# A change to a kernel

A Trainium2 kernel in raw Bass. Each change is traced through the code before it is run; then its result is given, and at the end why.

## The reference

~~~python
import numpy as np
import jax
import jax.numpy as jnp
def _softmax(x, axis=-1):
    return jax.nn.softmax(x, axis=axis)
def _gelu(x):
    return jax.nn.gelu(x, approximate=True)
def _silu(x):
    return jax.nn.silu(x)
def _sigmoid(x):
    return jax.nn.sigmoid(x)
def _layernorm(x, axis=-1, eps=1e-05):
    m = jnp.mean(x, axis=axis, keepdims=True)
    v = jnp.var(x, axis=axis, keepdims=True)
    return (x - m) / jnp.sqrt(v + eps)
def _scatter_add(tgt, idx, src, axis=0):
    return tgt.at[idx].add(src)
def _segment_sum(src, seg, n):
    return jax.ops.segment_sum(src, seg, n)
kernel_name = 'mk_adj_ffn_d1_adj_r2_cdc6bc'
def setup_inputs(seed: int=0):
    np.random.seed(seed)
    _w = jnp.asarray
    def _rec_inputs():
        import jax
        import jax.numpy as jnp
        _gk = jax.random.key(seed)
        x = -0.0005207 + 1.001 * jax.random.normal(jax.random.fold_in(_gk, 1), (8, 1024, 128), jnp.float32)
        _a = jax.random.bernoulli(jax.random.fold_in(_gk, 2), 0.00390625, (1024, 1024))
        _a = jnp.logical_or(_a, jnp.swapaxes(_a, -1, -2))
        _a = jnp.logical_or(_a, jnp.eye(1024, dtype=bool))
        adj = _a.astype(jnp.int32)
        return (x, adj)
    x, adj = _rec_inputs()
    def _L0_gnn_setup():
        import jax, jax.numpy as jnp
        import numpy as np
        import math
        CHUNK = 128
        NUM_HEADS = 4
        EPS = 1e-05
        key = jax.random.key(seed)
        ks = jax.random.split(key, 12)
        B, N, F = (4, 1024, 128)
        x = jax.random.normal(ks[0], (B, N, F), dtype=jnp.float32)
        adj_matrix = jax.random.randint(ks[1], (N, N), 0, 2, dtype=jnp.int32)
        s = 1.0 / math.sqrt(F)
        Wq = jax.random.normal(ks[2], (F, F), dtype=jnp.float32) * s
        bq = jnp.zeros((F,), dtype=jnp.float32)
        Wk = jax.random.normal(ks[3], (F, F), dtype=jnp.float32) * s
        bk = jnp.zeros((F,), dtype=jnp.float32)
        Wv = jax.random.normal(ks[4], (F, F), dtype=jnp.float32) * s
        bv = jnp.zeros((F,), dtype=jnp.float32)
        Wo = jax.random.normal(ks[5], (F, F), dtype=jnp.float32) * s
        bo = jnp.zeros((F,), dtype=jnp.float32)
        gamma = jnp.ones((F,), dtype=jnp.float32)
        beta = jnp.zeros((F,), dtype=jnp.float32)
        return {'x': x, 'adj_matrix': adj_matrix, 'Wq': Wq, 'bq': bq, 'Wk': Wk, 'bk': bk, 'Wv': Wv, 'bv': bv, 'Wo': Wo, 'bo': bo, 'gamma': gamma, 'beta': beta}
    _L0_gnn_all = _L0_gnn_setup()
    _L0_gnn_in = {k: v for k, v in _L0_gnn_all.items() if k in ('Wq', 'bq', 'Wk', 'bk', 'Wv', 'bv', 'Wo', 'bo', 'gamma', 'beta')}
    del _L0_gnn_all
    def _L0_ffn_setup():
        import jax, jax.numpy as jnp
        import numpy as np
        B, T, D, H, E = (16, 2048, 128, 256, 8)
        key = jax.random.key(seed)
        ks = jax.random.split(key, 5)
        x = jax.random.normal(ks[0], (B, T, D), dtype=jnp.float32)
        gate_w = jax.random.normal(ks[1], (D, E), dtype=jnp.float32) * 0.02
        gate_b = jnp.zeros((E,), dtype=jnp.float32)
        W1 = jax.random.normal(ks[2], (E, D, H), dtype=jnp.float32) * 0.02
        b1 = jnp.zeros((E, H), dtype=jnp.float32)
        W2 = jax.random.normal(ks[3], (E, H, D), dtype=jnp.float32) * 0.02
        b2 = jnp.zeros((E, D), dtype=jnp.float32)
        return {'x': x, 'gate_w': gate_w, 'gate_b': gate_b, 'W1': W1, 'b1': b1, 'W2': W2, 'b2': b2}
    _L0_ffn_all = _L0_ffn_setup()
    _L0_ffn_in = {k: v for k, v in _L0_ffn_all.items() if k in ('gate_w', 'gate_b', 'W1', 'b1', 'W2', 'b2')}
    del _L0_ffn_all
    return {'x': x, 'adj': adj, 'L0_gnn_Wq': _L0_gnn_in['Wq'], 'L0_gnn_bq': _L0_gnn_in['bq'], 'L0_gnn_Wk': _L0_gnn_in['Wk'], 'L0_gnn_bk': _L0_gnn_in['bk'], 'L0_gnn_Wv': _L0_gnn_in['Wv'], 'L0_gnn_bv': _L0_gnn_in['bv'], 'L0_gnn_Wo': _L0_gnn_in['Wo'], 'L0_gnn_bo': _L0_gnn_in['bo'], 'L0_gnn_gamma': _L0_gnn_in['gamma'], 'L0_gnn_beta': _L0_gnn_in['beta'], 'L0_ffn_gate_w': _L0_ffn_in['gate_w'], 'L0_ffn_gate_b': _L0_ffn_in['gate_b'], 'L0_ffn_W1': _L0_ffn_in['W1'], 'L0_ffn_b1': _L0_ffn_in['b1'], 'L0_ffn_W2': _L0_ffn_in['W2'], 'L0_ffn_b2': _L0_ffn_in['b2']}
def reference(x, adj, L0_gnn_Wq, L0_gnn_bq, L0_gnn_Wk, L0_gnn_bk, L0_gnn_Wv, L0_gnn_bv, L0_gnn_Wo, L0_gnn_bo, L0_gnn_gamma, L0_gnn_beta, L0_ffn_gate_w, L0_ffn_gate_b, L0_ffn_W1, L0_ffn_b1, L0_ffn_W2, L0_ffn_b2):
    import jax
    import jax.numpy as jnp
    def _L0_gnn_ref(x, adj_matrix, Wq, bq, Wk, bk, Wv, bv, Wo, bo, gamma, beta):
        import jax, jax.numpy as jnp
        import numpy as np
        import math
        CHUNK = 128
        NUM_HEADS = 4
        EPS = 1e-05
        B, N, Fin = x.shape
        H = NUM_HEADS
        Dout = Wq.shape[0]
        Dh = Dout // H
        Nc = N // CHUNK
        q = (x @ Wq.T + bq).reshape(B, N, H, Dh).transpose(0, 2, 1, 3)
        k = (x @ Wk.T + bk).reshape(B, N, H, Dh).transpose(0, 2, 1, 3)
        v = (x @ Wv.T + bv).reshape(B, N, H, Dh).transpose(0, 2, 1, 3)
        kc = k.reshape(B, H, Nc, CHUNK, Dh)
        vc = v.reshape(B, H, Nc, CHUNK, Dh)
        scores = jnp.einsum('bhnd,bhjcd->bhnjc', q, kc) / jnp.sqrt(jnp.asarray(Dh, dtype=q.dtype))
        scores = jnp.clip(scores, -10.0, 10.0)
        mask = adj_matrix.reshape(N, Nc, CHUNK)[None, None]
        scores = jnp.where(mask == 0, jnp.asarray(-10.0, scores.dtype), scores)
        attn = jax.nn.softmax(scores, axis=-1)
        ctx = jnp.einsum('bhnjc,bhjcd->bhnd', attn, vc)
        ctx = ctx.transpose(0, 2, 1, 3).reshape(B, N, Dout)
        out = ctx @ Wo.T + bo
        out = out + x
        mu = jnp.mean(out, axis=-1, keepdims=True)
        var = jnp.mean(jnp.square(out - mu), axis=-1, keepdims=True)
        out = (out - mu) * jax.lax.rsqrt(var + EPS) * gamma + beta
        return out
    def _L0_ffn_ref(x, gate_w, gate_b, W1, b1, W2, b2):
        import jax, jax.numpy as jnp
        import numpy as np
        B, T, D, H, E = (16, 2048, 128, 256, 8)
        Bb, Tt, Dd = x.shape
        Ee = gate_w.shape[1]
        xf = x.reshape(-1, Dd)
        N = xf.shape[0]
        logits = xf @ gate_w + gate_b
        probs = jax.nn.softmax(logits, axis=-1)
        top2_vals, top2_idx = jax.lax.top_k(probs, 2)
        cw = jnp.zeros((N, Ee), dtype=xf.dtype).at[jnp.arange(N)[:, None], top2_idx].add(top2_vals)
        def step(acc, params):
            w1, bb1, w2, bb2, we = params
            h = jax.nn.gelu(xf @ w1 + bb1, approximate=False)
            y = h @ w2 + bb2
            return (acc + we[:, None] * y, None)
        out, _ = jax.lax.scan(step, jnp.zeros_like(xf), (W1, b1, W2, b2, cw.T))
        return out.reshape(Bb, Tt, Dd)
    x = x + _L0_gnn_ref(_layernorm(x, axis=-1), adj, L0_gnn_Wq, L0_gnn_bq, L0_gnn_Wk, L0_gnn_bk, L0_gnn_Wv, L0_gnn_bv, L0_gnn_Wo, L0_gnn_bo, L0_gnn_gamma, L0_gnn_beta)
    x = x + _L0_ffn_ref(_layernorm(x, axis=-1), L0_ffn_gate_w, L0_ffn_gate_b, L0_ffn_W1, L0_ffn_b1, L0_ffn_W2, L0_ffn_b2)
    return x
_drawn_inputs = setup_inputs
def setup_inputs(seed=0):
    import zlib
    import numpy as np
    out = dict(_drawn_inputs(seed))
    spreads = {'L0_gnn_bq': (0.0, 0.573),
     'L0_gnn_bk': (0.0, 0.8),
     'L0_gnn_bv': (0.0, 0.1),
     'L0_gnn_bo': (0.0, 0.332),
     'L0_gnn_gamma': (1.0, 0.2),
     'L0_gnn_beta': (0.0, 0.1),
     'L0_ffn_gate_b': (0.0, 0.798),
     'L0_ffn_b1': (0.0, 0.8),
     'L0_ffn_b2': (0.0, 0.603)}
    factors = {'L0_ffn_gate_w': 4.645, 'L0_ffn_W1': 8.0, 'L0_ffn_W2': 8.0}
    for name, (base, spread) in spreads.items():
        noise = np.random.default_rng([zlib.crc32(name.encode()), seed]).standard_normal(out[name].shape)
        drawn = base * np.exp(spread * noise) if base else spread * noise
        out[name] = jnp.asarray(drawn.astype(out[name].dtype))
    for name, factor in factors.items():
        out[name] = (out[name] * factor).astype(out[name].dtype)
    return out
~~~

## The kernel

This version passes the check below. Parts that the changes do not touch are left out, as marked.

~~~python
from contextlib import ExitStack
import concourse.bass as bass
from concourse import mybir
ALU = mybir.AluOpType
ACT = mybir.ActivationFunctionType
AX = mybir.AxisListType
F32 = mybir.dt.float32
F16 = mybir.dt.float16
BF16 = mybir.dt.bfloat16
I32 = mybir.dt.int32
U32 = mybir.dt.uint32
P = 128
# ... lines 13 to 17 left out
NEWTON = 3
STAT_STEPS = 7 + 3 * NEWTON
def gnn_moe(nc, x, adj, Wq, bq, Wk, bk, Wv, bv, Wo, bo, gamma, beta, gate_w, gate_b, W1, b1, W2, b2, out):
    NB, N, D = x.shape
    T = N // P
    HEADS, DH = 4, 32
    E, _, HID = W1.shape
    KH = HID // P
    HALF = N // 2
# ... lines 27 to 37 stand in the diff
    ROW = D + 5
    RSTD, SHIFT, SHARES, TOKEN = D, D + 1, D + 2, D + 4
    BLOCKS = NB * N // P + PAIRS - 1
    SET = 2 * T
    GATED = (range(0, 1), range(1, 3), range(3, 5), range(5, 7), range(7, 8))
    SETS = len(GATED)
    AHEAD = 8
    assert D == P and HEADS * DH == D and N == 1024 and HALF == 512 and KH == 2 and E == 8
    QSCALE = float(DH) ** -0.5
    SCORE = QKSCALE * QKSCALE
    ctx = ExitStack()
    with ctx:
        def sb(name, shape, dt):
            return ctx.enter_context(nc.sbuf_tensor(name, shape, dt))
        def sem(name):
            return ctx.enter_context(nc.semaphore(name))
        ident = sb("ident", [P, P], F32)
        identb = sb("identb", [P, P], BF16)
# ... lines 56 to 64 left out
        bo_parts = sb("bo_parts", [1, 2, P], F16)
        bo_sum = sb("bo_sum", [1, P], F32)
        ones_row = sb("ones_row", [1, P], F16)
        unscale = sb("unscale", [2, P], F16)
        bv_total = sb("bv_total", [P, 1], F32)
        wqkv_hi = sb("wqkv_hi", [P, 3, P], F16)
        wqkv_lo = sb("wqkv_lo", [P, 3, P], F16)
# ... lines 72 to 77 left out
        ctx_sb = sb("ctx_sb", [P, RING, HALF], F32)
        adj_raw = [x1[:, NB - 4 + t, 0:N].bitcast(I32) for t in range(4)] + \
            [ctx_sb[:, 2 * t:2 * t + 2, :].rearrange("p r n -> p (r n)").bitcast(I32) for t in range(T - 4)]
        xn = sb("xn", [P, 3, T, P], F32)
        xT_hi = sb("xT_hi", [P, 2, HALF], F16)
        xT_lo = sb("xT_lo", [P, 2, HALF], F16)
        qk_hi = sb("qk_hi", [P, 4, HALF], F16)
        qk_lo = sb("qk_lo", [P, 4, HALF], F16)
        stack_mem = sb("stack_mem", [P, 2 * HEADS * N + 2 * T * P], F32)
        qstack, kstack = [stack_mem[:, HEADS * N * i:HEADS * N * (i + 1)].bitcast(F16)
                          .rearrange("p (a h n) -> p a h n", a=2, h=HEADS) for i in range(2)]
        v_sb = stack_mem[:, 2 * HEADS * N:].rearrange("p (a t d) -> p a t d", a=2, t=T)
        gather = sb("gather", [P, 2, GROUP, DH], F32)
        w_mem = [sb(f"w{1 + i // KH}_{i % KH}", [P, E * P], F32) for i in range(2 * KH)]
        prob_ring = sb("prob_ring", [P, 2 * HEADS * HALF + HALF // 2], F32)
        w1_raw, w2_k = w_mem[0:KH], w_mem[KH:2 * KH]
        def prob_at(s, u):
            r = s % 4
            part = w_mem[2 * r + u][:, :] if r < 2 else prob_ring[:, (2 * (r - 2) + u) * 2 * HALF:(2 * (r - 2) + u + 1) * 2 * HALF]
            return part.rearrange("p (h n) -> p h n", h=2)
# ... lines 98 to 105 stand in the diff
        vec_raw = ctxT[0:E * KH + 3, 0, 0:P]
        res = sb("res", [P, 2, TH, P], F32)
        wqkvo_raw = res[:, 0, :, :]
        stats = sb("stats", [P, 4 * T, 6], F32)
        mean, shift, msq, var_e, rstd = [
            sb(name, [P, NB * T], F32) for name in ("mean", "shift", "msq", "var_e", "rstd")]
        shift2 = sb("shift2", [P, 2, TH], F32)
        stats2 = sb("stats2", [P, TH, 6], F32)
        moments2 = sb("moments2", [P, 2, TH, 2], F32)
# ... lines 115 to 118 left out
        def take(*dims):
# ... lines 120 to 122 left out
            first = sum(taken)
# ... lines 124 to 140 left out
        region, before, amount, offset, start, column, steps = [take(1) for _ in range(7)]
# ... lines 142 to 147 left out
        valid_rows = take(P)[0:1, :].bitcast(F16).rearrange("p (c n) -> p c n", c=2)
# ... lines 149 to 153 left out
        b2_split = xn[0:E, 0, 1, :].bitcast(F16).rearrange("p (i d) -> p i d", i=2)
        b2_ring = ctxT[0:2, :, :].rearrange("p a n -> p (a n)").bitcast(F16).rearrange("p (r n) -> p r n", r=AHEAD)
        blk = ctx_sb[:, :, :].rearrange("p r n -> p (r n)")[:, 0:AHEAD * ROW].rearrange("p (r c) -> p r c", c=ROW)
        blk_x2 = ctx_sb[:, :, :].rearrange("p r n -> p (r n)")[:, AHEAD * ROW:AHEAD * (ROW + P)].rearrange("p (r d) -> p r d", r=AHEAD)
# ... lines 158 to 163 left out
        score_ps = ctx.enter_context(nc.psum_tensor("score_ps", [P, 4, HALF], F32))
        sum_ps = ctx.enter_context(nc.psum_tensor("sum_ps", [P, 2, HALF], F32))
        side_ps = ctx.enter_context(nc.psum_tensor("side_ps", [P, 2, HALF], F32))
        den_ps = side_ps[:, 1, 0:HALF // 2]
        qk_dram = nc.dram_tensor("qk_dram", (4, P, N), F16, kind="Internal").ap()
        b2_dram = nc.dram_tensor("b2_dram", (2, E * E, 2 * P), F16, kind="Internal").ap()
# ... lines 170 to 174 left out
        consts_ready = sem("consts_ready")
# ... lines 176 to 206 left out
        den_added = sem("den_added")
        ctx_copied = sem("ctx_copied")
        rinv_ready = sem("rinv_ready")
        rspread_ready = sem("rspread_ready")
        scaled_ready = sem("scaled_ready")
        chunk_added = sem("chunk_added")
        tail_step = sem("tail_step")
# ... lines 214 to 252 left out
        rows_begun = sem("rows_begun")
        blk_turned = sem("blk_turned")
        blk_hi_ready = sem("blk_hi_ready")
        blk_lo_ready = sem("blk_lo_ready")
        z_done = sem("z_done")
        gelu_done = sem("gelu_done")
        y_done = sem("y_done")
        half_done = sem("half_done")
        target_ready = sem("target_ready")
# ... lines 262 to 267 stand in the diff
        TABLE_OPS = 29
        BATCHES = (range(0, 1), range(1, NB - 4), range(NB - 4, NB))
        def wait(eng, s, value):
            if not isinstance(value, int) or value > 0:
                eng.wait_ge(s, value)
        def batches(body):
            for b in range(NB):
                body(b)
        out_rows = out.rearrange("b n d -> (b n) d")
        def from_all(v, b, t):
# ... lines 278 to 280 left out
        def x1_rows(first, end=None):
# ... lines 282 to 285 left out
        def _(sp):
# ... lines 287 to 295 left out
                sp.dma_start(vec_raw[E * KH + i:E * KH + i + 1, :], v.rearrange("(o d) -> o d", o=1)).then_inc(w_loaded, 16)
            load_x(1)
            adj_v = adj.rearrange("(t p) k -> p t k", t=T)
            for t in range(T):
                sp.dma_start(adj_raw[t], adj_v[:, t, :]).then_inc(adj_loaded[t], 16)
            for i, v in enumerate((bo, gamma, beta)):
                sp.dma_start(rows_bc[:, i, :], v.partition_broadcast(P)).then_inc(rows_loaded, 16)
            sp.dma_start(gate_b_bc[:], gate_b.partition_broadcast(P)).then_inc(rows_loaded, 16)
            sp.dma_start(gate_raw[:], gate_w).then_inc(rows_loaded, 16)
            sp.wait_ge(mask_made, T)
            load_x(2)
            sp.wait_ge(consts_ready, CONSTS)
            zeros_and_ones = gather[:, :, :, :].rearrange("p c j d -> p (c j d)")
            for r in range(PAIRS + 1):
                sp.dma_start(rows_dram[CAP * r:CAP * r + P, :], zeros_and_ones[:, 0:ROW]).then_inc(rows_begun, 16)
            sp.wait_ge(ctx_done, STEPS * NB)
            sp.wait_ge(den_added, STEPS * NB)
            for k in range(KH):
                sp.dma_start(w1_raw[k][:, :].rearrange("p (e n) -> p e n", e=E),
                             W1.rearrange("e d (k n) -> k d e n", k=KH)[k]).then_inc(ffn_w_loaded, 16)
                sp.dma_start(w2_k[k][:, :].rearrange("p (e d) -> p e d", e=E),
                             W2.rearrange("e (k p) d -> k p e d", p=P)[k]).then_inc(ffn_w_loaded, 16)
            sp.wait_ge(res_ready, 2 * LAST)
            sp.dma_start(b2_raw, b2).then_inc(ffn_w_loaded, 16)
            sp.wait_ge(b2_ready, 1)
# ... lines 321 to 328 left out
            sp.wait_ge(chunk_added, STEPS * NB)
# ... lines 330 to 335 left out
                    sp.wait_ge(target_ready, i - AHEAD + 1)
                    sp.wait_ge(rows_ready, i - AHEAD + 1)
                sp.dma_start(blk[:, i % AHEAD, :], rows_dram[bass.ds(first, P), :]).then_inc(blk_loaded[i % AHEAD], 16)
                sp.dma_start(b2_ring[:, i % AHEAD, :],
                             b2_dram[:, bass.ds(pair_at, 1), :].rearrange("i o d -> i (o d)")).then_inc(b2_loaded[i % AHEAD], 16)
            for i in range(AHEAD):
                sp.wait_ge(stored[i], 16 * len(range(i, BLOCKS, AHEAD)))
        @block.gpsimd
        def _(pool):
            pool.memset(ident[:], 0.0).then_inc(consts_ready, 1)
            pool.memset(identb[:], 0.0).then_inc(consts_ready, 1)
            pool.memset(gather[:], 0.0).then_inc(consts_ready, 1)
            pool.memset(shift2[:], 0.0).then_inc(x1_ready, 1)
            pool.memset(neg_half[:], -0.5).then_inc(rstd2_ready, 1)
# ... lines 350 to 361 stand in the diff
                for i in range(E - 2):
                    pool.memset(row_ends[:, i:i + 1], float((i + 1) * (i + 2) // 2)).then_inc(consts_made, 1)
                pool.memset(onesb[:], 1.0).then_inc(consts_made, 1)
                pool.memset(earlier[:], 0.0).then_inc(consts_made, 1)
                pool.iota(xn[:, 2, 0, 0:TILES].bitcast(I32), [[P, TILES]], channel_multiplier=1).then_inc(consts_made, 1)
                pool.iota(xn[:, 2, 1, 0:PAIRS].bitcast(I32), [[1, PAIRS]], channel_multiplier=0).then_inc(consts_made, 1)
                pool.iota(xn[:, 2, 2, 0:1].bitcast(I32), [[1, 1]], channel_multiplier=1).then_inc(consts_made, 1)
                pool.wait_ge(consts_made, E + (E - 2) + 5)
                pool.affine_select(out=earlier[:], in_=earlier[:], compare_op=ALU.is_ge, fill=1.0, base=0,
                                   pattern=[[-1, P]], channel_multiplier=1).then_inc(consts_made, 1)
            def add_beta(bb):
                pool.wait_ge(xn_ready, 2 * bb + 2)
                pool.tensor_tensor(x1_tiles(bb), x1_tiles(bb), rows_bc[:, 2:3, :].to_broadcast([P, T, P]),
                                   ALU.add).then_inc(x_beta_ready, 1)
            def normalise(b, s):
                g, k, half = STEPS * b + s, s % T, s // T
# ... lines 378 to 384 stand in the diff
                else:
                    pool.wait_ge(chunk_added, g)
                    pool.tensor_tensor(fresh, fresh, by, ALU.mult).then_inc(scaled_ready, 1)
                    pool.wait_ge(scaled_ready, (T - 1) * n + k)
                    if k == T - 1:
                        wait(pool, wo_done, n - 1)
                    pool.tensor_tensor(ctxT[:, half, :] if k == T - 1 else ctx_acc[:], ctx_acc[:], fresh,
                                       ALU.add).then_inc(chunk_added, 1)
            def post_root(n):
                pool.wait_ge(moments2_ready, n + 1)
                wait(pool, y_ready, n - 1)
# ... lines 396 to 439 left out
                pool.indirect_dma_start(out_rows, bass.IndirectOffsetOnAxis(target[:, i % AHEAD:i % AHEAD + 1], 0),
                                        stage[:, i % AHEAD, :], None, bounds_check=NB * N - 1,
                                        oob_is_err=False).then_inc(stored[i % AHEAD], 16)
            def body(b, par=None):
                par = b % 2 if par is None else par
                first, last = isinstance(b, int) and b == 0, isinstance(b, int) and b == LAST
                second = isinstance(b, int) and b == 1
                for s in range(STEPS):
                    if s == 0 and not first and not second:
# ... lines 449 to 458 stand in the diff
                        post_final(b - 1, 0)
                    if s == 9 and not last:
                        add_beta(b + 1)
            batches(body)
            post_root(2 * LAST - 1)
            normalise(LAST, STEPS - 8)
            normalise(LAST, STEPS - 7)
            root3(0)
            normalise(LAST, STEPS - 6)
            normalise(LAST, STEPS - 5)
            root3(1)
            post_final(LAST - 1, 1)
            post_root(2 * LAST)
            root3(2)
            post_final(LAST, 0)
            root3(3)
            scatter(range(0, T))
            post_root(2 * LAST + 1)
            post_final(LAST, 1)
# ... lines 478 to 487 left out
        def _(act):
# ... lines 489 to 498 left out
            def prep_xn(bb, tiles):
                if tiles[0] == 0:
                    act.wait_ge(shift_ready, min(bb, 2) + 1)
                    wait(act, res_ready, 2 * (bb - 2))
# ... lines 503 to 518 left out
            def qk_high(bb, i, bank=0):
                act.wait_ge(qk_proj_done, 4 * bb + i + 1)
                wait(act, parts_stored, 64 * (bb - 1) + 32 * (i // 2 + 1))
# ... lines 522 to 528 left out
            def stack_parts(bb, par, i):
# ... lines 530 to 532 left out
                for r, part in enumerate(order):
                    if r == 0:
                        wait(act, qk_done, 2 * STEPS * (bb - 1))
                    act.dma_start(dst[DH * r:DH * r + DH, par, :, :],
# ... lines 537 to 541 left out
            def ctx_copy(b, s):
                g = STEPS * b + s
                act.wait_ge(ctx_done, g + 1)
                wait(act, chunk_added, g - RING + 1)
                act.activation(ctx_sb[:, g % RING, :], sum_ps[:, s % 2, :], ACT.Copy).then_inc(ctx_copied, 1)
# ... lines 547 to 567 left out
            def body(b, par=None):
                par = b % 2 if par is None else par
                first, last = isinstance(b, int) and b == 0, isinstance(b, int) and b == LAST
                second = isinstance(b, int) and b == 1
                for s in range(STEPS):
                    exp(b, s, 0)
                    if s > DEPTH:
                        ctx_copy(b, s - DEPTH - 1)
                    elif not first:
                        ctx_copy(b - 1, s - DEPTH - 1 + STEPS)
                    if not last:
# ... lines 579 to 585 left out
                    if not last:
# ... lines 587 to 597 left out
            for s in range(STEPS - DEPTH - 1, STEPS):
                ctx_copy(LAST, s)
            post_y(2 * LAST - 1, range(TH))
# ... lines 601 to 610 left out
            def x2T_copy(c):
# ... lines 612 to 614 left out
                wait(act, gate_done, c - 1)
# ... lines 616 to 620 left out
            def w1_high(k):
                if k == 0:
                    act.wait_ge(ffn_w_loaded, 16 * (2 * KH + 1))
                    act.wait_ge(chunk_added, STEPS * NB)
# ... lines 625 to 634 left out
            post_y(2 * LAST, range(TH))
# ... lines 636 to 640 left out
            post_y(2 * LAST + 1, range(TH))
# ... lines 642 to 654 left out
            def blk_high(i):
                act.wait_ge(blk_turned, i + 1)
                wait(act, z_done, 2 * (i - AHEAD) + 2)
                act.activation(blk_hi[:, i % AHEAD, :], side(i % 2)[:, 0:P], ACT.Copy).then_inc(blk_hi_ready, 1)
            experts = [[act.alloc_register(f"expert_{j}_{n}") for n in range(8)] for j in range(2)]
            def load_experts(c):
                last = min(4 * c + 4, BLOCKS)
                act.load(experts[c % 2][0:2 * (last - 4 * c)], act_table[0:1, 8 * c:2 * last])
            def gelu(i, e):
# ... lines 664 to 666 left out
                wait(act, y_done, 2 * (i - 4) + e + 1)
# ... lines 668 to 683 left out
        def _(dve):
# ... lines 685 to 744 left out
                dve.tensor_copy(pair_no[:], xn[:, 2, 1, 0:PAIRS].bitcast(I32)).then_inc(zeros_made, 1)
                dve.tensor_copy(lane[:], xn[:, 2, 2, 0:1].bitcast(I32)).then_inc(zeros_made, 1)
            def clip(b, s, u):
                dve.wait_ge(qk_done, 2 * STEPS * b + 2 * s + u + 1)
                if u == 0:
                    wait(dve, ctx_done, STEPS * b + s - 3)
                    wait(dve, den_added, STEPS * b + s - 3)
                k, half = s % T, s // T
                dve.scalar_tensor_tensor(
# ... lines 754 to 771 stand in the diff
                n = 2 * b + half
                dve.wait_ge(wo_done, n + 1)
                wait(dve, x1_ready, n)
                dve.tensor_tensor(res[:, half, :, :], side_tiles(0), xn[:, b % 3, half * TH:half * TH + TH, :],
                                  ALU.add).then_inc(res_ready, 1)
            def post_stats(n):
                dve.wait_ge(res_ready, n + 1)
                wait(dve, moments2_ready, n)
                for t in range(TH):
                    ins = dve.bn_stats(stats2[:, t, :], res[:, n % 2, t, :])
                ins.then_inc(stats2_done, 1)
            def post_moments(n):
                dve.wait_ge(stats2_done, n + 1)
                wait(dve, shift2_ready, n - 1)
# ... lines 786 to 799 left out
            for t in range(T):
                dve.wait_ge(adj_loaded[t], 16)
                dve.tensor_scalar(mask_at(t), adj_raw[t].rearrange("p (k q) -> p k q", k=T), 0.0, 2 * LIMIT * SCORE,
                                  ALU.not_equal, ALU.mult).then_inc(mask_made, 1)
# ... lines 804 to 813 left out
            def body(b, par=None):
                par = b % 2 if par is None else par
                first, last = isinstance(b, int) and b == 0, isinstance(b, int) and b == LAST
                second = isinstance(b, int) and b == 1
                for s in range(STEPS):
                    if first and s < T:
                        dve.wait_ge(limit_ready, s + 1)
                    if first and s == 0:
                        dve.wait_ge(mask_turned, T)
                    clip(b, s, 0)
                    if not last:
                        if s in (3, 4):
                            xT_low(b + 1, s - 3)
# ... lines 827 to 848 stand in the diff
                    if first and s == 14:
                        prep_rsqrt(2)
            batches(body)
            def stats_of(b):
                dve.wait_ge(x1_ready, 2 * b + 3)
                wait(dve, moments3_ready, b - 1)
                for t in range(T):
                    ins = dve.bn_stats(stats3[:, b % 2 * T + t, :], x1_tiles(b)[:, t, :])
                ins.then_inc(stats3_done, 1)
# ... lines 858 to 885 left out
            def gate_choice(g):
# ... lines 887 to 911 left out
                wait(dve, slot_ready, g)
# ... lines 913 to 917 left out
                wait(dve, prefix_done, g)
# ... lines 919 to 1040 left out
            def blk_norm(i):
                row = blk[:, i % AHEAD, :]
                dve.wait_ge(blk_loaded[i % AHEAD], 16 * (i // AHEAD + 1))
                wait(dve, blk_turned, i - AHEAD + 1)
                dve.tensor_scalar(blk_x2[:, i % AHEAD, :], row[:, 0:D], row[:, RSTD:RSTD + 1], row[:, SHIFT:SHIFT + 1], ALU.mult,
                                  ALU.add).then_inc(blk_normed, 1)
            def blk_low(i):
                dve.wait_ge(blk_hi_ready, i + 1)
                wait(dve, z_done, 2 * (i - AHEAD) + 2)
# ... lines 1050 to 1052 left out
            def load_experts(c):
                last = min(4 * c + 4, BLOCKS)
                dve.load(experts[c % 2][0:2 * (last - 4 * c)], pe_table[0:1, 8 * c:2 * last])
            def w1_copy(i, e):
                u = 2 * i + e
                at = dve.snap(experts[i // 4 % 2][2 * (i % 4) + e], min_val=0, max_val=(E - 1) * P)
                wait(dve, z_done, u - 3)
                dve.tensor_copy(w1_ring[:, u % 4, :], w1_parts[:, bass.ds(4 * at, 4 * P)]).then_inc(w1_copied, 1)
            def combine(i):
                row = blk[:, i % AHEAD, :]
                dve.wait_ge(blk_loaded[i % AHEAD], 16 * (i // AHEAD + 1))
                wait(dve, stored[i % AHEAD], 16 * (i // AHEAD))
                dve.scalar_tensor_tensor(out=target[:, i % AHEAD:i % AHEAD + 1], in0=row[:, TOKEN:TOKEN + 1],
                                         scalar=float(CAP - 1), in1=barred[:, i:i + 1], op0=ALU.min,
                                         op1=ALU.max).then_inc(target_ready, 1)
                dve.wait_ge(y_done, 2 * i + 2)
                dve.scalar_tensor_tensor(out=stage[:, i % AHEAD, :], in0=sum_ps[:, i % 2, 0:P], scalar=row[:, SHARES:SHARES + 1],
                                         in1=row[:, 0:D], op0=ALU.mult, op1=ALU.add).then_inc(half_done, 1)
                dve.wait_ge(half_done, i + 1)
                dve.scalar_tensor_tensor(out=stage[:, i % AHEAD, :], in0=sum_ps[:, i % 2, P:2 * P],
# ... lines 1073 to 1093 stand in the diff
            dve.memset(count, 0.0).then_inc(zeros_made, 1)
            for v in (needs, ends_a, ends_b):
# ... lines 1096 to 1104 stand in the diff
            post_stats(2 * LAST)
            post_moments(2 * LAST)
            gate_logits(0)
            stats_of(2)
            gate_choice(0)
            stats_of(3)
            gate_slots(0)
            gate_logits(1)
            post_res(LAST, 1)
            post_stats(2 * LAST + 1)
            post_moments(2 * LAST + 1)
# ... lines 1116 to 1123 left out
            dve.wait_ge(chunk_added, STEPS * NB)
# ... lines 1125 to 1154 left out
                    blk_low(i + 3)
                    w1_copy(i + 3, 0)
                    w1_copy(i + 3, 1)
                combine(i)
        @block.tensor
        def _(pe):
            def turn(dst, src, idn):
                return pe.transpose(dst, src, idn)
            def three(dst, a_hi, a_lo, b_hi, b_lo):
# ... lines 1164 to 1170 stand in the diff
            ins.then_inc(w_turned, 1)
            pe.matmul(side(1)[:, 0:E * KH + 3], vec_raw, ident[0:E * KH + 3, 0:E * KH + 3],
                      start=True, stop=True).then_inc(w_turned, 1)
            def xT(bb, c, bank=0):
                pe.wait_ge(xn_ready, 2 * bb + c + 1)
                for t in range(TH):
                    ins = turn(side_tiles(bank)[:, t, :], xn[:, bb % 3, c * TH + t, :], ident[:])
                ins.then_inc(xT_done, 1)
            def qk_proj(bb, i, bank=0):
# ... lines 1180 to 1188 left out
            def scores(b, par, s, u):
# ... lines 1190 to 1192 left out
                wait(pe, clip_done, 2 * STEPS * b + 2 * s + u - 1)
                for h in (2 * u, 2 * u + 1):
                    ins = pe.matmul(score_ps[:, h, :], kstack[:, par, h, k * P:k * P + P],
                                    qstack[:, par, h, half * HALF:half * HALF + HALF], start=True, stop=True)
                ins.then_inc(qk_done, 1)
            def contexts(b, par, s):
                k, g = s % T, STEPS * b + s
                if s == 0:
                    pe.wait_ge(v_ready, 2 * b + 2)
                pe.wait_ge(exp_done, 2 * g + 2)
                wait(pe, ctx_copied, g - 1)
                for h in range(HEADS):
                    head = slice(DH * h, DH * h + DH)
                    ins = pe.matmul(sum_ps[head, s % 2, :], v_sb[:, par, k, head], prob_at(s, h // 2)[:, h % 2, :],
# ... lines 1207 to 1221 stand in the diff
                for i in range(2):
                    pe.matmul(side_tiles(0), ones_row[0:1, :], bo_parts[:, i:i + 1, :].to_broadcast([1, TH, P]),
                              start=(i == 0), stop=False)
                pe.wait_ge(chunk_added, T * (n + 1))
                for t in range(TH):
                    ins = pe.matmul(side_tiles(0)[:, t, :], ctxT[:, n % 2, t * P:t * P + P], woT[:], start=False,
                                    stop=(t == TH - 1))
                ins.then_inc(wo_done, 1)
            pe.wait_ge(w_split, 5)
# ... lines 1231 to 1242 left out
            for k in range(T):
# ... lines 1244 to 1247 left out
                for t in range(T):
                    ins = turn(side(k % 2).bitcast(BF16)[:, t * P:t * P + P], mask_at(t)[:, k, :], identb[:])
# ... lines 1250 to 1252 left out
            def body(b, par=None):
                par = b % 2 if par is None else par
                first, last = isinstance(b, int) and b == 0, isinstance(b, int) and b == LAST
                m, n, bb = 2 * b - 1, 2 * b, b + 1
                def next_scores(s, u):
                    if s + 1 < STEPS:
                        scores(b, par, s + 1, u)
                    elif not last:
                        scores(b + 1, 1 - par, 0, u)
                def old_contexts(s):
                    if s >= DEPTH:
                        contexts(b, par, s - DEPTH)
                    elif not first:
                        contexts(b - 1, 1 - par, s - DEPTH + STEPS)
                def old_denominators(s):
                    if s >= DEPTH:
                        denominators(b, s - DEPTH)
                    elif not first:
                        denominators(b - 1, s - DEPTH + STEPS)
                for s in range(STEPS):
# ... lines 1273 to 1275 left out
                    if not last:
                        if s == 2:
                            wait(pe, res_ready, m - 1)
# ... lines 1279 to 1288 left out
                    if s == 8 and not first:
                        if not last:
                            pe.wait_ge(qk_lo_ready, 4 * bb + 4)
                        else:
                            pe.wait_ge(res_ready, m - 1)
                        wo(n - 2)
                    if s == 10 and not last:
                        if first:
                            pe.wait_ge(qk_lo_ready, 4 * bb + 4)
                        else:
                            pe.wait_ge(res_ready, m)
                        v_proj(bb, 0)
# ... lines 1301 to 1313 stand in the diff
                    else:
                        old_contexts(s)
                        next_scores(s, 1)
                        old_denominators(s)
            batches(body)
            for s in range(STEPS - DEPTH, STEPS):
                contexts(LAST, LAST % 2, s)
                denominators(LAST, s)
            pe.wait_ge(res_ready, 2 * LAST)
            wo(2 * LAST)
            def turn_x2(c):
                pe.wait_ge(x2_ready, c + 1)
                wait(pe, x2T_ready, c - 1)
                b, half = c // 2, c % 2
                for t in range(TH):
                    ins = turn(score_ps[:, c % 2, t * P:t * P + P], x2_mem[:, T * b + half * TH + t, :], ident[:])
                ins.then_inc(x2T_done, 1)
            def gate(c):
                pe.wait_ge(x2T_ready, c + 1)
                g = [c // 2 in of for of in GATED].index(True)
                if c == 2 * GATED[g].start:
                    wait(pe, gate_dve, GATE_OPS * (g - 2) + 1)
# ... lines 1336 to 1353 left out
            def turn_table():
                pe.wait_ge(table_step, 23)
                pe.wait_ge(res_ready, 2 * NB)
                for c in range(5):
                    ins = pe.matmul(side(c // 4)[0:1, c % 4 * P:c % 4 * P + P], block_cols[:, c:c + 1], ident[:], start=True, stop=True)
# ... lines 1359 to 1363 left out
            def turn_blk(i):
                pe.wait_ge(blk_normed, i + 1)
                wait(pe, blk_lo_ready, i - 1)
                turn(side(i % 2)[:, 0:P], blk_x2[:, i % AHEAD, :], ident[:]).then_inc(blk_turned, 1)
            experts = [[pe.alloc_register(f"expert_{j}_{n}") for n in range(8)] for j in range(2)]
            def load_experts(c):
                last = min(4 * c + 4, BLOCKS)
                pe.load(experts[c % 2][0:2 * (last - 4 * c)], pe_table[0:1, 8 * c:2 * last])
            def hidden(i, e):
# ... lines 1373 to 1376 left out
                wait(pe, gelu_done, u - 3)
# ... lines 1378 to 1383 left out
            def second(i, at, next_at):
# ... lines 1385 to 1388 left out
                wait(pe, rows_ready, i - 1)
# ... lines 1390 to 1408 left out
            pe.wait_ge(res_ready, 2 * LAST + 1)
            wo(2 * LAST + 1)
# ... lines 1411 to 1463 left out
~~~

## The check

Each version is built for the chip and then run in the instruction-level simulator with its race detector on. The run must end, and the outputs must be finite and agree with the reference within bounds. A version can fail by a data race, a semaphore race, a deadlock, NaN or inf, wrong values, a read of memory that it has not written, or a refusal by the build. The simulator fills memory that was never written with NaN and refuses most reads of bytes that still belong to an earlier tile. The race detector takes semaphore waits and drains, with what follows from them, as order. Queue order serves between TensorE's matmuls and transposes, except in the row-tile case below; on another engine it does not order a compute instruction's write after an earlier compute instruction's read, whatever the distance. It also counts as data races, when nothing orders them, two engines on one PSUM bank and 32-partition quadrant, reads included; two matmuls from different row tiles of one tiling mode into one bank and quadrant; and two Pool instructions in which different Q7 cores both read or both write the same 16 partitions, the cores being counted from each operand's start partition. A wait on an engine's compute instruction covers its earlier compute instructions. Most reads of SBUF or PSUM bytes last written under another tensor's name are refused, padding included.

## Change 1, to the kernel above

~~~diff
--- before.py
+++ after.py
@@ -27,11 +27,12 @@
     TH = T // 2
     STEPS = 2 * T
     STACKS = 8
-    GROUP = 4
-    GROUPS = STEPS // GROUP
-    RING = 3 * GROUP
+    GROUP = 8
+    TAIL = 4
+    RING = 12
+    SPREADS = 8
     DEPTH = 2
-    LAG = GROUP + 4
+    LAG = 12
     PAIRS = E * (E - 1) // 2
     CAP = NB * N
     DUMMY = PAIRS * CAP
@@ -98,8 +99,8 @@
         def mask_at(t):
             return w_mem[t // 2][:, t % 2 * HALF:(t % 2 + 1) * HALF].bitcast(BF16).rearrange("p (k q) -> p k q", k=T)
         rinv = prob_ring[:, 2 * HEADS * HALF:]
-        rspread = sb("rspread", [P, 2 * GROUP, HALF], F32)
-        w1_parts = rspread[:, GROUP:2 * GROUP, :].rearrange("p r n -> p (r n)").bitcast(F16)
+        rspread = sb("rspread", [P, SPREADS, HALF], F32)
+        w1_parts = rspread[:, SPREADS // 2:SPREADS, :].rearrange("p r n -> p (r n)").bitcast(F16)
         w1_split = w1_parts.rearrange("p (e i k n) -> p e i k n", e=E, i=2, k=KH)
         ctx_acc = sb("ctx_acc", [P, HALF], F32)
         ctxT = sb("ctxT", [P, 2, HALF], F32)
@@ -262,6 +263,18 @@
         rows_ready = sem("rows_ready")
         stored = [sem(f"stored{i}") for i in range(AHEAD)]
         LAST = NB - 1
+        SIZES = [GROUP] * (LAST * STEPS // GROUP) + [TAIL] * (STEPS // TAIL)
+        STARTS = [sum(SIZES[:G]) for G in range(len(SIZES) + 1)]
+        def group_of(g):
+            G = [STARTS[G] <= g < STARTS[G + 1] for G in range(len(SIZES))].index(True)
+            return G, g - STARTS[G]
+        SPREAD_BY = (7, 8, 9, 11, 13, 15, 17, 18, 19, 20, 21, 22, 23, 24, 25, 26)
+        CHUNK_BY = (5, 6, 7, 8, 10, 11, 13, 14, 16, 18, 19, 20, 21, 22, 23, 24)
+        def due(g, late, by):
+            if g < STEPS * LAST:
+                return range(max(g - late, 0), g - late + 1)
+            s, first = g - STEPS * LAST, STEPS * (LAST - 1)
+            return range(first + (by[s - 1] if s else STEPS - late), first + by[s])
         CONSTS = 4 + 2 * GROUP + 2
         MORE_CONSTS = E + (E - 2) + 6
         GATE_OPS = 27
@@ -350,12 +363,12 @@
             pool.memset(ones_row[:], 1.0).then_inc(bo_step, 1)
             pool.memset(unscale[:], 1.0 / WSCALE).then_inc(consts_ready, 1)
             pool.wait_ge(consts_ready, 4)
+            for m in (ident, identb):
+                pool.affine_select(out=m[:], in_=m[:], compare_op=ALU.not_equal, fill=1.0, base=0,
+                                   pattern=[[-1, P]], channel_multiplier=1).then_inc(consts_ready, 1)
             for c in range(2):
                 for j in range(GROUP):
                     pool.memset(gather[:, c, j, 2 * j + c:DH:2 * GROUP], 1.0).then_inc(consts_ready, 1)
-            for m in (ident, identb):
-                pool.affine_select(out=m[:], in_=m[:], compare_op=ALU.not_equal, fill=1.0, base=0,
-                                   pattern=[[-1, P]], channel_multiplier=1).then_inc(consts_ready, 1)
             def more_consts():
                 for e in range(E):
                     pool.memset(rank[:, e:e + 1], float(E - e)).then_inc(consts_made, 1)
@@ -378,7 +391,7 @@
                 n = 2 * b + half
                 pool.wait_ge(ctx_copied, g + 1)
                 pool.wait_ge(rspread_ready, g + 1)
-                fresh, by = ctx_sb[:, g % RING, :], rspread[:, s % (2 * GROUP), :]
+                fresh, by = ctx_sb[:, g % RING, :], rspread[:, s % SPREADS, :]
                 if k == 0:
                     wait(pool, chunk_added, g)
                     pool.tensor_tensor(ctx_acc[:], fresh, by, ALU.mult).then_inc(chunk_added, 1)
@@ -449,10 +462,8 @@
                         post_root(2 * b - 3)
                     if s == 12 and not first:
                         post_root(2 * b - 2)
-                    if s >= LAG:
-                        normalise(b, s - LAG)
-                    elif not first:
-                        normalise(b - 1, s - LAG + STEPS)
+                    for n in due(STEPS * b + s, LAG, CHUNK_BY):
+                        normalise(n // STEPS, n % STEPS)
                     if s == 5 and not first and not second:
                         post_final(b - 2, 1)
                     if s == 14 and not first:
@@ -754,18 +765,18 @@
                     out=prob_at(s, u), in0=score_ps[:, 2 * u:2 * u + 2, :], scalar=-LIMIT * SCORE,
                     in1=limit[:, k:k + 1, half * HALF:half * HALF + HALF].to_broadcast([P, 2, HALF]),
                     op0=ALU.max, op1=ALU.min).then_inc(clip_done, 1)
-            def invert(b, i):
-                G = GROUPS * b + i
-                dve.wait_ge(den_added, GROUP * (G + 1))
-                wait(dve, rspread_ready, GROUP * G)
+            def invert(G):
+                dve.wait_ge(den_added, STARTS[G + 1])
+                wait(dve, rspread_ready, STARTS[G])
                 dve.reciprocal(rinv[:], den_ps).then_inc(rinv_ready, 1)
             def spread(b, s):
-                g, j = STEPS * b + s, s % GROUP
+                g = STEPS * b + s
+                G, j = group_of(g)
                 if j == 0:
-                    dve.wait_ge(rinv_ready, g // GROUP + 1)
-                wait(dve, chunk_added, g - 2 * GROUP + 1)
+                    dve.wait_ge(rinv_ready, G + 1)
+                wait(dve, chunk_added, g - SPREADS + 1)
                 for c in range(2):
-                    ins = dve.stream_shuffle(rspread[:, s % (2 * GROUP), c * (HALF // 2):(c + 1) * (HALF // 2)], rinv[:],
+                    ins = dve.stream_shuffle(rspread[:, s % SPREADS, c * (HALF // 2):(c + 1) * (HALF // 2)], rinv[:],
                                              [2 * j + c] * DH)
                 ins.then_inc(rspread_ready, 1)
             def post_res(b, half):
@@ -827,22 +838,20 @@
                         if s in (5, 6, 7, 8):
                             qk_low(b + 1, s - 5)
                     if not first:
-                        if s in (9, 13):
-                            post_res(b - 1, s // 13)
-                        if s in (9, 13):
-                            post_stats(2 * b - 2 + s // 13)
+                        if s in (9, 14):
+                            post_res(b - 1, s // 14)
+                        if s in (9, 14):
+                            post_stats(2 * b - 2 + s // 14)
                         if s in (11, 15):
                             post_moments(2 * b - 2 + s // 15)
-                    if s % GROUP == 2:
-                        if s > GROUP:
-                            invert(b, s // GROUP - 1)
-                        elif not first:
-                            invert(b - 1, GROUPS - 1)
+                    g = STEPS * b + s
+                    if g - 2 in STARTS[1:] and (not last or s == 2):
+                        invert(STARTS.index(g - 2) - 1)
                     clip(b, s, 1)
-                    if s >= GROUP + 2:
-                        spread(b, s - GROUP - 2)
-                    elif not first:
-                        spread(b - 1, s - GROUP - 2 + STEPS)
+                    for n in due(g, GROUP + 2, SPREAD_BY):
+                        if last and n in STARTS[:-1] and n >= STEPS * LAST:
+                            invert(STARTS.index(n))
+                        spread(n // STEPS, n % STEPS)
                     if first and s in (9, 10, 11, 13):
                         i = (9, 10, 11, 13).index(s)
                         prep_stats(2, BATCHES[2][i:i + 1])
@@ -1073,21 +1082,21 @@
                                          scalar=row[:, SHARES + 1:SHARES + 2], in1=stage[:, i % AHEAD, :], op0=ALU.mult,
                                          op1=ALU.add).then_inc(rows_ready, 1)
             def last_contexts():
-                g, first = STEPS * LAST, STEPS - GROUP
+                g, first = STEPS * LAST, STEPS - TAIL
                 slots = [ctx_sb[:, (g + s) % RING, :] for s in range(first, STEPS)]
                 dve.wait_ge(ctx_copied, STEPS * NB)
                 for s in range(first, STEPS):
                     dve.wait_ge(rspread_ready, g + s + 1)
-                    dve.tensor_tensor(slots[s - first], slots[s - first], rspread[:, s % (2 * GROUP), :], ALU.mult).then_inc(tail_step, 1)
-                for j in range(1, GROUP):
-                    dve.wait_ge(tail_step, GROUP + j - 1)
+                    dve.tensor_tensor(slots[s - first], slots[s - first], rspread[:, s % SPREADS, :], ALU.mult).then_inc(tail_step, 1)
+                for j in range(1, TAIL):
+                    dve.wait_ge(tail_step, TAIL + j - 1)
                     dve.tensor_tensor(slots[0], slots[0], slots[j], ALU.add).then_inc(tail_step, 1)
-                dve.wait_ge(tail_step, 2 * GROUP - 1)
+                dve.wait_ge(tail_step, 2 * TAIL - 1)
                 dve.wait_ge(chunk_added, g + first)
                 dve.wait_ge(wo_done, 2 * LAST)
-                dve.tensor_tensor(ctxT[:, 1, :], ctx_acc[:], slots[0], ALU.add).then_inc(chunk_added, GROUP)
-            spread(LAST, STEPS - GROUP - 2)
-            spread(LAST, STEPS - GROUP - 1)
+                dve.tensor_tensor(ctxT[:, 1, :], ctx_acc[:], slots[0], ALU.add).then_inc(chunk_added, TAIL)
+            spread(LAST, STEPS - TAIL - 2)
+            spread(LAST, STEPS - TAIL - 1)
             dve.wait_ge(exp_done, 2 * STEPS * NB)
             dve.wait_ge(rows_begun, 16 * (PAIRS + 1))
             dve.memset(chosen[:, SET, :], 0.0).then_inc(zeros_made, 1)
@@ -1096,9 +1105,9 @@
                 dve.memset(v[:, 0:16], 0.0)
             dve.tensor_copy(x1_rows(0, NB)[:, :, TOKEN], token_no[:])
             stats_of(0)
-            invert(LAST, GROUPS - 1)
-            for j in range(GROUP):
-                spread(LAST, STEPS - GROUP + j)
+            invert(len(SIZES) - 1)
+            for j in range(TAIL):
+                spread(LAST, STEPS - TAIL + j)
             stats_of(1)
             last_contexts()
             post_res(LAST, 0)
@@ -1164,7 +1173,7 @@
                 pe.matmul(dst, a_hi, b_hi, start=True, stop=False)
                 pe.matmul(dst, a_hi, b_lo, start=False, stop=False)
                 return pe.matmul(dst, a_lo, b_hi, start=False, stop=True)
-            pe.wait_ge(consts_ready, CONSTS)
+            pe.wait_ge(consts_ready, 4 + 2)
             pe.wait_ge(w_loaded, 16 * 8)
             for i in range(4):
                 ins = turn(side_tiles(0)[:, i, :], wqkvo_raw[:, i, :], ident[:])
@@ -1207,15 +1216,17 @@
                                     start=True, stop=True, tile_position=(0, DH * h))
                 ins.then_inc(ctx_done, 1)
             def denominators(b, s):
-                j = s % GROUP
+                G, j = group_of(STEPS * b + s)
+                if b == 0 and s == 0:
+                    pe.wait_ge(consts_ready, CONSTS)
                 if j == 0:
-                    wait(pe, rinv_ready, GROUPS * b + s // GROUP)
+                    wait(pe, rinv_ready, G)
                 pe.wait_ge(exp_done, 2 * (STEPS * b + s) + 2)
                 for c in range(2):
                     for h in range(HEADS):
                         ins = pe.matmul(den_ps[DH * h:DH * h + DH, :], gather[:, c, j, :],
                                         prob_at(s, h // 2)[:, h % 2, c * (HALF // 2):(c + 1) * (HALF // 2)],
-                                        start=(j == 0 and c == 0), stop=(j == GROUP - 1 and c == 1),
+                                        start=(j == 0 and c == 0), stop=(j == SIZES[G] - 1 and c == 1),
                                         tile_position=(0, DH * h))
                 ins.then_inc(den_added, 1)
             def wo(n):
@@ -1301,13 +1312,13 @@
                     if s == 11 and not last:
                         pe.wait_ge(v_ready, 2 * bb + 1)
                         v_proj(bb, 1)
-                    if s == 12 and not first:
+                    if s == 13 and not first:
                         if last:
                             pe.wait_ge(res_ready, m)
                         else:
                             pe.wait_ge(v_ready, 2 * bb + 2)
                         wo(m)
-                    if s % GROUP == (DEPTH - 1) % GROUP:
+                    if STEPS * b + s - DEPTH + 1 in STARTS:
                         old_denominators(s)
                         next_scores(s, 1)
                         old_contexts(s)
~~~

### Trace

**1. Hunks in order.**
- Constants: GROUP 4→8; TAIL=4, RING=12 (as before), SPREADS=8 (the old 2*GROUP); LAG 8→12. Through GROUP, `gather` grows from 1024 to 2048 B per partition.
- `rspread`/`w1_parts`: renamed sizes, same bytes.
- SIZES, STARTS, `group_of`, SPREAD_BY, CHUNK_BY, `due`.
- Pool constants: both affine selects move ahead of the gather memsets.
- `normalise`: the slot uses SPREADS, and the calls go by `due`.
- `invert(G)` and `spread`: group indices from STARTS; semaphores `den_added`, `rinv_ready`, `rspread_ready`, `chunk_added`.
- DVE body: `post_res`/`post_stats` move from s=13 to 14; invert placement changes.
- `last_contexts` and the final spreads use TAIL.
- PE: first wait becomes 6; `denominators` regrouped; `wo(m)` moves from s=12 to 13; the order test uses STARTS.

**2. Constants.** LAST=7 and STEPS=16. SIZES is fourteen 8s and four 4s. STARTS is 0, 8, …, 104, 112, 116, 120, 124, 128. The gather grows by 1 KiB; the whole SBUF total cannot be formed, because many `sb` lines are left out. CONSTS = 4+16+2 = 22, which equals the memsets of ident, identb, gather and unscale, 16 stripes and two selects.

**3. Does PE's wait for 6 cover the identities?** Pool waits for 4, then issues the two selects as increments 5 and 6, with the stripes after them. Reaching 6 therefore means both selects. PE first reads the gather in `denominators(0, 0)`, which has `pe.wait_ge(consts_ready, CONSTS)`. SP still waits for CONSTS before copying `zeros_and_ones`. Columns 128..132 of that row are now c=0, j=4, d=0..4; the stripe there starts at d=8, so they are zero. TOKEN stays 0, as it was before at c=1, j=0, d=4. The order holds.

**4. Ordinary batches, by hand.** At g=10, `g - 2 = 8` is in STARTS[1:], so `invert(0)` runs. It needs den_added 8, and chunk 7's denominators run at PE step 9 ahead of `next_scores(s, 1)` and `old_contexts(s)`, since 9-2+1=8. Spread 0 follows at g=10 (late=10), and normalise 0 on Pool at g=12. At g=18, `invert(1)` waits for rspread_ready 8; spread 7 ran at g=17. Chunk 8's denominators, at the end of PE step 10, wait for rinv_ready 1, which DVE gives before `clip(b, s, 1)` of that step. That clip's scores were issued at PE step 9. No cycle appears.

Spread n needs chunk n-8, normalised at step n+4, while the spread runs at n+10. `ctx_copy` of n, on ACT at step n+3, needs chunk n-12, which Pool does at step n. The ring of 12 suffices.

**5. Does `wo(m)` at s=13 find its data?** It needs chunk_added 16b, thus chunk 16b-1, normalised at s=11 after its spread at DVE s=9. DVE `post_res(b-1, 1)` at s=14 waits for that wo. Its moments stay at s=15, after post_stats at 14. Pool's `post_root(2b-2)` at s=12 depends on DVE s=11 and on wo at PE s=8, whose chunk 16b-9 is normalised at s=3. The next batch's write of side bank 0 at s=2 is guarded by res_ready. It closes without a loop.

**6. Last batch: do `due` and the tables join up?** Spreads: g=111 gives 101; s=0 gives range(102,103). Then 103, 104, 105–106, 107–108, 109–110, 111–112, 113, 114, 115, 116, 117, 118, 119, 120, 121 at s=15; afterwards 122, 123 and 124–127. None is missed. Chunks: g=111 gives 99, s=0 gives 100, s=4 gives 104–105, s=9 gives 112–113, s=15 gives 119. The tail does 120–123, and `last_contexts` does 124–127.

Inverts: 13 at s=2; 14 with spread 112 at s=6 (den_added 116 from PE step 5); 15 at s=10; 16 at s=14; 17 after the loop. Chunk 116's denominators at the end of PE step 6 wait for rinv_ready 15, which DVE supplies after `clip(7,6,1)`, itself fed by PE step 5. Spread 112 needs chunk_added 105, and chunk 104 is at Pool s=4. No deadlock follows.

**7. `last_contexts`.** Slots (124..127)%12 = 4..7. There are four multiplies and three adds, seven tail_step increments, and `2 * TAIL - 1` = 7. chunk_added waits for 124 and adds 4, giving 128.

**8. What do the denominators hold in a short group?** The stripe line is `gather[:, c, j, 2 * j + c:DH:2 * GROUP]`, now with period 16. Pair (j,c) fills output rows d with d%16 = 2j+c. A group of eight has pairs 0..15 and so fills all 32 rows of each head's quadrant. A tail group has j=0..3, pairs 0..7: rows 0..7 and 16..23 get sums. Rows 8..15 and 24..31 receive only zero gather columns.

The first matmul has `start=(j == 0 and c == 0)` and writes all 32 rows. The Trainium skill's PSUM page says a first_mm write overwrites its output, so these rows become 0.0 rather than retaining older sums. Every later matmul adds zero times finite probabilities. At stop they are exactly 0.0.

**9. Who reads those rows?** `dve.reciprocal(rinv[:], den_ps)` takes all 128 partitions and 256 columns. In `invert(14)`, `(15)`, `(16)` and `(17)`, half the rows are 1/0, an inf, written to `rinv`. With the former GROUP of 4 and period 8, pairs 0..7 covered every row, so no zero was inverted; groups 0..13 now are clean as well.

Does the inf reach the result? `stream_shuffle` selects row `2 * j + c`, at most 7 in a tail group, so `rspread` receives finite values. Yet rinv itself holds inf and is the shuffle's source operand. No printed line replaces those rows before the shuffle, and an inf on the way is a failure of its own kind in this check.

**10. Remaining places.** Is rinv overwritten too early? Invert waits for `rspread_ready` at STARTS[G]: for 15 that is 116, after spread 115 at s=9. Is den_ps overwritten too early? The j==0 wait on `rinv_ready` G orders PE after the reciprocal. Shuffle indices reach at most 15, inside 32. Tile positions and operand memories are unaltered.

**11. Weighing.** Ordering, counts and slots hold in the printed lines. One fault is certain on every schedule: `invert(14)` in the last batch takes reciprocals of zero rows and writes inf to `rinv`. The outputs would probably remain right, so a pass remains possible if only outputs are examined. The forecast is a stop for a non-finite value on the way.

Verdict before the run: it produces NaN or inf (chance of passing: 27 in 100).

### Result

The version produced NaN or inf.

~~~text
NonfiniteError: prob_ring has 16384 nonfinite elements, 50%
~~~

## Trying a fix

Steps 8 and 9 found this fault. `rinv` is the last 256 columns of `prob_ring`: 128 × 256 = 32768 elements, half of them 16384, the message's count and 50%. `invert(14)` is its first writer. A repair must put positive sums in every `den_ps` row.

~~~diff
--- before.py
+++ after.py
@@ -1224,9 +1224,11 @@
                 pe.wait_ge(exp_done, 2 * (STEPS * b + s) + 2)
                 for c in range(2):
-                    for h in range(HEADS):
-                        ins = pe.matmul(den_ps[DH * h:DH * h + DH, :], gather[:, c, j, :],
-                                        prob_at(s, h // 2)[:, h % 2, c * (HALF // 2):(c + 1) * (HALF // 2)],
-                                        start=(j == 0 and c == 0), stop=(j == SIZES[G] - 1 and c == 1),
-                                        tile_position=(0, DH * h))
+                    for slot in range(j, GROUP, SIZES[G]):
+                        for h in range(HEADS):
+                            ins = pe.matmul(den_ps[DH * h:DH * h + DH, :], gather[:, c, slot, :],
+                                            prob_at(s, h // 2)[:, h % 2, c * (HALF // 2):(c + 1) * (HALF // 2)],
+                                            start=(j == 0 and c == 0 and slot == j),
+                                            stop=(slot == GROUP - 1 and c == 1),
+                                            tile_position=(0, DH * h))
                 ins.then_inc(den_added, 1)
             def wo(n):
~~~

A tail chunk now uses slots j and j + 4, so pairs 0..15 all receive softmax sums and no zero reaches `reciprocal`. Groups of eight keep their single slot. Only the first matmul per head starts the group, the last stops it, and `den_added` still rises once per chunk. The tail gains PE matmuls but no memory or semaphore. The remaining risk is a later fault in the last batch, whose waits appear to close. Chance of passing: 88 in 100.

The patched version passed the check.

The pass confirms that the inf is gone and that the last batch closes; it was not run on a chip. The patch removes the inf and keeps the whole change, at the cost of eight extra PE matmuls per tail chunk. In a tail group it changes only rows of `rinv` that no spread selects, so it mends what the check counts and leaves the result as it was. In the cause, "`invert(14)` is its first writer" is false: `invert(0)` writes `rinv` first, and `invert(14)` is the first to write inf. "must put positive sums" is too strict: any finite nonzero divisor in the unread rows would do.

## Why change 1 failed

The deciding rule comes from the check and its message: the source operand that a shuffle reads may hold no nonfinite value, whether or not the shuffle selects it. Before the change, `GROUP` 4 gave the stripes of `gather` period 8, and every group was full, so its eight pairs covered each row that `dve.reciprocal(rinv[:], den_ps)` reads. By the code, `[2 * j + c] * DH` picks rows up to 7 in a short group, which are finite; a chip's outputs would likely be unharmed (not run).

On a chip. Only the checker objects to this; by the code and the pages no harm to the result on a chip follows (not run).

The trace in hindsight. Steps 8 and 9 decided it. The message settles step 11's doubt whether an inf that no output uses counts as a failure. One slip: step 5 says "chunk 16b-1, normalised at s=11", with its spread "at DVE s=9"; in the last batch the tables put chunk 111 at s=8 and its spread at s=6, earlier than stated and harmless. Step 2 left the SBUF total open because of left-out lines; the run got past the build. Step 6 found no deadlock in the last batch and step 7 found that its counts close; the patched version's pass agrees.

To carry over. When a group size changes but some groups stay smaller, check that the selector pattern built from the larger size still leaves a nonzero divisor in every row that a whole-tile reciprocal reads, even rows that no later line selects.
